# A change to a kernel

A Trainium2 kernel in raw Bass. Each change is traced through the code before it is run; then its result is given, and at the end why.

## The inputs

From the reference program:

~~~python
kernel_name = 'mk_metaformer_d4_conv_nhwc384_r4_c60a18'
~~~

The reference program's inputs, by name, type and shape:

~~~text
x: float32 [16, 16, 16, 96]
L0_conv_Wqkv: float32 [96, 288]
L0_conv_bqkv: float32 [288]
L0_conv_Wm: float32 [96, 96]
L0_conv_bm: float32 [96]
L0_conv_rel_table: float32 [49, 3]
L0_ffn_W1: float32 [384, 96]
L0_ffn_b1: float32 [384]
L0_ffn_W2: float32 [96, 384]
L0_ffn_b2: float32 [96]
L1_conv_w_qkv: float32 [96, 288]
L1_conv_w_out: float32 [96, 96]
L1_conv_b_out: float32 [96]
L1_ffn_gate_w: float32 [96, 4]
L1_ffn_gate_b: float32 [4]
L1_ffn_w1: float32 [4, 96, 384]
L1_ffn_b1: float32 [4, 384]
L1_ffn_w2: float32 [4, 384, 96]
L1_ffn_b2: float32 [4, 96]
L2_conv_w_pw1: float32 [96, 192]
L2_conv_star_scale: float32 [1]
L2_conv_star_bias: float32 [1]
L2_conv_w1: float32 [2, 8, 24, 24]
L2_conv_b1: float32 [2, 8, 24]
L2_conv_w2: float32 [2, 8, 24, 24]
L2_conv_b2: float32 [2, 8, 24]
L2_conv_w_pw2: float32 [192, 96]
L2_ffn_gate_w: float32 [96, 4]
L2_ffn_gate_b: float32 [4]
L2_ffn_w1: float32 [4, 96, 384]
L2_ffn_b1: float32 [4, 384]
L2_ffn_w2: float32 [4, 384, 96]
L2_ffn_b2: float32 [4, 96]
L3_conv_pwconv1_w: float32 [96, 192]
L3_conv_act1_scale: float32 [1]
L3_conv_act1_bias: float32 [1]
L3_conv_fc1_w: float32 [96, 24]
L3_conv_mlp_scale: float32 [1]
L3_conv_mlp_bias: float32 [1]
L3_conv_fc2_w: float32 [24, 768]
L3_conv_complex_weights: float32 [14, 8, 4, 2]
L3_conv_pwconv2_w: float32 [192, 96]
L3_ffn_gate_w: float32 [96, 4]
L3_ffn_gate_b: float32 [4]
L3_ffn_w1: float32 [4, 96, 384]
L3_ffn_b1: float32 [4, 384]
L3_ffn_w2: float32 [4, 384, 96]
L3_ffn_b2: float32 [4, 96]
~~~

## The kernel

This version passes the check below. Parts that the changes do not touch are left out, as marked.

~~~python
import numpy as np
import concourse.bass as bass
from concourse import mybir
from contextlib import ExitStack
F32 = mybir.dt.float32
F32R = mybir.dt.float32r
ALU = mybir.AluOpType
ACT = mybir.ActivationFunctionType
AX = mybir.AxisListType
P = 128
IMGS, HW, C = 16, 16, 96
TOK = IMGS * HW * HW
TILES = TOK // P
GT = 4
GROUPS = TILES // GT
GTOK = GT * P
HEADS, DH = 3, 32
# ... lines 18 to 22 left out
WF = HW // 2 + 1
FR = HW * WF
# ... lines 25 to 35 left out
def program(nc, a, out):
    ctx = ExitStack()
    with ctx:
        def sb(name, shape, dt=F32):
            return ctx.enter_context(nc.sbuf_tensor(name, shape, dt))
        def sem(name):
            return ctx.enter_context(nc.semaphore(name))
        PS = ctx.enter_context(nc.psum_tensor("PS", [P, 8, 512], F32))
        def bank(i, n=512, rows=P):
            return PS[0:rows, i, 0:n]
# ... lines 46 to 72 left out
        SC = sb("SC", [P, HEADS, GT, 64])
# ... lines 74 to 77 left out
        rc = sb("rc", [P, HEADS * GT])
# ... lines 79 to 110 left out
        H = [sb(f"H{i}", [P, CK, GTOK]) for i in range(2)]
# ... lines 112 to 115 left out
        cg = sb("cg", [P, GT, EXP, EXP])
        ce = sb("ce", [P, GT, EXP, EXP])
        rk = sb("rk", [P, GT, EXP])
        me = sb("me", [P, GT, EXP])
        s1 = sb("s1", [P, GT])
# ... lines 121 to 131 stand in the diff
        BB = [sb(f"BB{i}", [P, BL // 2]) for i in range(2)]
        hflat = [H[i][:, :, :].rearrange("p a b -> p (a b)") for i in range(2)]
        WID = (2 * P, MED)
        R, HH = ([hflat[0][:, o:o + GT * w].rearrange("p (t m) -> p t m", t=GT) for w in WID] for o in (0, 1024))
        XP = [hflat[0][:, o:o + 1152].rearrange("p (q i f) -> p q i f", q=4, i=2) for o in (2048, 3200)]
        O1 = hflat[0][:, 4352:4352 + 1152].rearrange("p (q n) -> p q n", q=4)
        Z = hflat[1][:, 4608:4608 + 1152].rearrange("p (q n) -> p q n", q=4)
# ... lines 139 to 146 stand in the diff
        FX = hflat[0][:, CH * FT * P:CH * FT * P + FT * C].rearrange("p (t c) -> p t c", t=FT)
        FT_BANKS = (slice(0, 2), slice(5, 7))
        YH = hflat[0][:, 0:CH * FT * P].rearrange("p (c n) -> p c n", c=CH)
        EH = hflat[0][0:49, 0:16 * P].rearrange("p (j n) -> p j n", j=16)
        cwx = sb("cwx", [112, 2 * NF])
        RB = sb("RB", [112, FR])
        CW = sb("CW", [NF, 3 * FR])
        CWS = sb("CWS", [P, 3 * FR], F32R)
# ... lines 155 to 168 left out
        MA = hflat[1][0:C, 0:1152].rearrange("p (q r n) -> p q r n", q=4, r=2)
        MB = hflat[1][0:C, 1152:2304].rearrange("p (q r n) -> p q r n", q=4, r=2)
        xin, x_first, watt, wffn, wmoe, wfft = (sem(n) for n in ("xin", "x_first", "watt", "wffn", "wmoe", "wfft"))
        ms_p, ms_v, ones_v, split_v = (sem(n) for n in ("ms_p", "ms_v", "ones_v", "split_v"))
        bias_pe, bias_v = sem("bias_pe"), sem("bias_v")
        wt_pe, wt_v, wm_s = sem("wt_pe"), sem("wt_v"), sem("wm_s")
        st_v, ag_p, xn_p = (sem(n) for n in ("st_v", "ag_p", "xn_p"))
        tp_pe, hi_a, lo_v, xt_used = (sem(n) for n in ("tp_pe", "hi_a", "lo_v", "xt_used"))
# ... lines 177 to 184 stand in the diff
        fst_v, fag_p, fxn_p = (sem(n) for n in ("fst_v", "fag_p", "fxn_p"))
        cl_v, ge_a, fd_pe, y2_v = (sem(n) for n in ("cl_v", "ge_a", "fd_pe", "y2_v"))
        up_pe, gelu_a, dn_pe, gate_v, gexp_p, comb_v = (
            sem(n) for n in ("up_pe", "gelu_a", "dn_pe", "gate_v", "gexp_p", "comb_v"))
        part_v = sem("part_v")
        h_pe, r_a, sq_a, h_v, dft_pe, xf_a, m1_pe, o1_a, m2_pe, z_a = (
            sem(n) for n in ("h_pe", "r_a", "sq_a", "h_v", "dft_pe", "xf_a", "m1_pe", "o1_a", "m2_pe", "z_a"))
        c_v, zx_p, o_v, pp_pe, ps_a, id_pe = (sem(n) for n in ("c_v", "zx_p", "o_v", "pp_pe", "ps_a", "id_pe"))
        cw_pe, cw_a, w_pe, prod_v, y_p, pool_v, f1_pe, rt_a, rt_v, f2_pe, rt_pe, rt_x, le_a = (
# ... lines 194 to 200 stand in the diff
        AB = 8
        NWFFT = 4 + 2 + 4 + 5 + 2 * (8 + 4) + 5
        BY_IMAGE = (0, 2, 1, 3)
        DB, PB, IB = ((3, 5, 4, 6), (6, 5, 4, 0)), ((0, 1), (2, 1)), (2, 3)
        def xt(g, t):
# ... lines 206 to 216 left out
        def has(g, n, least=0, most=GROUPS - 1):
            return not isinstance(g, int) or least <= g + n <= most
        def after(eng, s, value):
            if not (isinstance(value, int) and value <= 0):
                eng.wait_ge(s, value)
        def attention_walk(eng, body):
            walk(eng, body, -2, 1, 4, GROUPS - 1)
        def moe_walk(eng, body):
            walk(eng, body, -1, 1, 4, GROUPS - 1)
        def mixer_walk(eng, body):
            walk(eng, body, -1, 1, 4, GROUPS - 1)
        PREPS = {0: 7, 2: 9, 3: 9, 4: 9, 5: 9, 6: 9, 7: 7}
        EPS = {0: EPS_C, 2: EPS_C, 3: EPS_T, 4: EPS_C, 5: EPS_T, 6: EPS_C, 7: EPS_T}
        def eps_of(phase, n):
            return EPS[phase + 1] if isinstance(n, int) and n >= GROUPS else EPS[phase]
        @block.sync
        def _(sp):
            with nc.allow_non_contiguous_dma(reason="small weights"):
                n = TILES // 4
                for i in range(4):
                    sp.dma_start(X[:, i * n * C:(i + 1) * n * C].rearrange("p (i c) -> p i c", c=C),
                                 a["x"][i * n * P:(i + 1) * n * P, :].rearrange("(i p) c -> p i c", p=P))\
                      .then_inc(xin if i else x_first, 16)
                sp.dma_start(w1raw[:], a["L0_ffn_W1"].rearrange("(c p) i -> p c i", p=P)).then_inc(wffn, 16)
                sp.dma_start(w2raw[:], a["L0_ffn_W2"]).then_inc(wffn, 16)
                sp.dma_start(b1c[:], a["L0_ffn_b1"].rearrange("(c p) -> p c", p=P)).then_inc(wffn, 16)
                sp.dma_start(b2bc[:], a["L0_ffn_b2"].partition_broadcast(P)).then_inc(wffn, 16)
                for i, nm in enumerate(("L1_ffn", "L2_ffn", "L3_ffn")):
                    sp.wait_ge(split_v, (4, EW[0] + 2, EW[1] + 2)[i])
                    sp.dma_start(raw[0:C, :].rearrange("c (e h) -> c e h", e=EXP),
                                 a[nm + "_w1"].rearrange("e c h -> c e h")).then_inc(wm_s, 16)
                    sp.dma_start(raw[C:C + 1, :], a[nm + "_b1"].rearrange("(a e) h -> a (e h)", a=1)).then_inc(wm_s, 16)
                    if i > 0:
                        continue
                    for x, nx in enumerate(("L1_ffn", "L2_ffn", "L3_ffn")):
                        sp.dma_start(GWr[x][0:C, :], a[nx + "_gate_w"]).then_inc(wmoe, 16)
                        sp.dma_start(GWr[x][C:C + 1, :], a[nx + "_gate_b"].rearrange("(a n) -> a n", a=1)).then_inc(wmoe, 16)
                        sp.dma_start(B2[x][:].rearrange("p e d -> p (e d)"),
                                     a[nx + "_b2"].rearrange("e d -> (e d)").partition_broadcast(P))\
                            .then_inc(wmoe, 16)
# ... lines 257 to 263 stand in the diff
                        w2 = a["L2_conv_w_pw2" if l == 0 else "L3_conv_pwconv2_w"]
                        if l == 0:
                            sp.dma_start(PWr[l][:].rearrange("i (b k) -> i b k", b=BL)[:, :, 0:BK],
                                         a[f"{nc_}_{w}"].rearrange("i (b k) -> i b k", b=BL)).then_inc(wfft, 16)
                            for b in range(4):
                                sp.dma_start(PO[l][b * BR:b * BR + BK, :, :],
# ... lines 270 to 276 stand in the diff
                    for l in range(2):
                        w, b = a[f"L2_conv_w{l + 1}"], a[f"L2_conv_b{l + 1}"]
                        for k in range(2):
                            for r in range(2):
                                for o in range(2):
                                    rows, cols = (slice(64 * x + BR * k, 64 * x + BR * k + BK) for x in (r, o))
                                    sp.dma_start(BW[l][rows, :, cols],
                                                 w[int(r != o)].rearrange("(q k) i o -> k i q o", k=2)[k]).then_inc(wfft, 16)
                                sp.dma_start(BB[l][64 * r + BR * k:64 * r + BR * k + BK, :],
                                             b[r].rearrange("(q k) i -> k i q", k=2)[k]).then_inc(wfft, 16)
                    sp.dma_start(cwx[:], a["L3_conv_complex_weights"].rearrange("h w f r -> (h w) (f r)")).then_inc(wfft, 16)
                    sp.dma_start(fc1[:], a["L3_conv_fc1_w"]).then_inc(wfft, 16)
                    sp.dma_start(fc2[:], a["L3_conv_fc2_w"]).then_inc(wfft, 16)
                    sp.dma_start(msb[:, 0:1], a["L3_conv_mlp_scale"].partition_broadcast(24)).then_inc(wfft, 16)
                    sp.dma_start(msb[:, 1:2], a["L3_conv_mlp_bias"].partition_broadcast(24)).then_inc(wfft, 16)
            for g in range(GROUPS):
                sp.wait_ge(xu[7], g + 1)
                sp.dma_start(out[g * GTOK:(g + 1) * GTOK, :].rearrange("(i p) c -> p i c", p=P),
                             X[:, g * GT * C:(g + 1) * GT * C].rearrange("p (i c) -> p i c", c=C)).then_inc(stored, 16)
            sp.wait_ge(stored, 16 * GROUPS)
        @block.gpsimd
        def _(pool):
# ... lines 299 to 302 left out
            def normalise(m, eps, n, have, part, x, xn, turned, done):
                def rows(v):
                    return v[:, 0:n].unsqueeze(2).to_broadcast([P, n, C])
# ... lines 306 to 311 left out
                pool.tensor_tensor(mdif[:, 0:n], mdif[:, 0:n], mdif[:, 0:n], ALU.mult)
                pool.tensor_scalar(mean[:, 0:n], msum[:, 0:n], 0.5, None, ALU.mult)
                pool.tensor_scalar(m2[:, 0:n], m2[:, 0:n], 1.0 / C, eps, ALU.mult, ALU.add).then_inc(part, 1)
                pool.wait_ge(part, 6 * m + 2)
                pool.tensor_tensor(ve[:, 0:n], mdif[:, 0:n], quarter[:, 0:n], ALU.mult).then_inc(part, 1)
# ... lines 317 to 323 left out
                pool.tensor_tensor(xn, xn, rows(rs), ALU.mult).then_inc(done, 1)
            def prep(phase, k, n):
                x = xg(n - GROUPS if isinstance(n, int) and n >= GROUPS else n)
                normalise(8 * k + n, eps_of(phase, n), GT, st_v, ag_p, x, XN[:], tp_pe, xn_p)
            def attention(phase, k):
# ... lines 329 to 334 stand in the diff
                    if has(g, 0):
                        pool.wait_ge(gate_v, NGV * (8 * e + g) + 4)
                        pool.tensor_tensor(ex[:, :, :].rearrange("p t e -> p (t e)"), euler[:],
                                           dl[:, :, :].rearrange("p t e -> p (t e)"), ALU.pow).then_inc(gexp_p, 1)
                    if has(g, 2, 2, PREPS[phase]):
                        prep(phase, k, g + 2)
                    if has(g, 0):
                        b, n = 8 * e + g, 3 * (8 * e + g)
                        pool.wait_ge(gate_v, NGV * b + NGV)
                        pool.tensor_tensor(GB, G[:].unsqueeze(3).to_broadcast([P, GT, EXP, C]),
                                           B2[e][:].unsqueeze(1).to_broadcast([P, GT, EXP, C]), ALU.mult).then_inc(gb_p, 1)
                        pool.wait_ge(gb_p, n + 1)
                        pool.tensor_tensor(GB[:, :, 0:2, :], GB[:, :, 0:2, :], GB[:, :, 2:4, :], ALU.add).then_inc(gb_p, 1)
                        pool.wait_ge(gb_p, n + 2)
                        pool.tensor_tensor(GB[:, :, 0, :], GB[:, :, 0, :], GB[:, :, 1, :], ALU.add).then_inc(gb_p, 1)
                        pool.wait_ge(gb_p, n + 3)
                        pool.wait_ge(comb_v, 4 * b + 4)
                        x = xg(g).rearrange("p (t c) -> p t c", t=GT)
                        pool.tensor_tensor(x, x, GB[:, :, 0, :], ALU.add).then_inc(xu[phase], 1)
# ... lines 354 to 360 left out
                            .then_inc(zx_p, 1)
                if has(g, 3, 2, PREPS[4]):
                    prep(4, 3, g + 3)
            def mixer3(g, p):
                if has(g, 0):
# ... lines 366 to 372 stand in the diff
            prep(0, 0, 0)
            prep(0, 0, 1)
            for i in range(2):
                ins = pool.memset(PA[i], 0.0)
            ins.then_inc(ms_p, 1)
            for i in range(2):
                pool.memset(BW[i][:], 0.0)
                pool.memset(BB[i][:], 0.0)
            pool.memset(PO[0][:], 0.0)
            pool.memset(PWr[0][:], 0.0).then_inc(ms_p, 1)
            pool.memset(PF[:], 0.0).then_inc(ms_p, 1)
            attention(0, 0)
            for q in range(FG):
                normalise(q, EPS_T, FT, fst_v, fag_p, X[:, q * FT * C:(q + 1) * FT * C], FX, ft_pe, fxn_p)
            prep(2, 1, 0)
            prep(2, 1, 1)
            attention(2, 1)
            pool.wait_ge(wmoe, 16 * 12)
            moe(3, 2, 0)
            mixer_walk(pool, mixer2)
            moe(5, 4, 1)
            mixer_walk(pool, mixer3)
            moe(7, 6, 2)
        @block.scalar
        def _(act):
            with nc.allow_non_contiguous_dma(reason="small weights"):
                act.dma_start(ident[:], a["k_ident"]).then_inc(watt, 16)
                act.dma_start(raw[0:C, 0:3 * C], a["L0_conv_Wqkv"]).then_inc(watt, 16)
# ... lines 401 to 411 left out
            def prep_hi(m, p):
                act.wait_ge(tp_pe, m + 1)
                after(act, xt_used, m - 1)
                act.activation(XH[p][0:C, :], TB, ACT.Copy).then_inc(hi_a, 1)
            def ffn_hi(q):
                act.wait_ge(ft_pe, q + 1)
                act.activation(FH[0:C, :].rearrange("p (u n) -> p u n", u=2), PS[0:C, FT_BANKS[min(q, 1)], 0:3 * P], ACT.Copy)\
                   .then_inc(fh_a, 1)
            def attention(phase, ka):
                bs = 32 if ka == 0 else 64
                def body(g, p):
                    n, m = 8 * ka + g, 8 * ka + g
                    if ka == 0 and isinstance(g, int) and g == GROUPS - 1:
# ... lines 425 to 431 stand in the diff
                    if has(g, 0) and ka == 1:
                        after(act, pv_pe, n)
                        for h in range(2):
                            act.wait_ge(ptp_pe, 3 * g + h + 1)
                            act.activation(PT[:, h, :], bank(h), ACT.Copy).then_inc(pt_a, 1)
                    if has(g, 1) and ka == 1:
                        act.wait_ge(sub_v, n + 2)
                        act.activation(SC[:, :, :, 0:bs], SC[:, :, :, 0:bs], ACT.Exp).then_inc(exp_a, 1)
                    if has(g, 0):
                        act.wait_ge(pv_pe, n + 1)
                        after(act, wo_pe, n)
                        act.activation(OT[0:C, :], bank(6, 512, C), ACT.Copy).then_inc(ot_a, 1)
                    if has(g, 2):
                        act.wait_ge(q_pe, n + 3)
                        after(act, s_pe, n + 2)
                        act.activation(qT[0:C, :], bank(0, 512, C), ACT.Copy, scale=QSCALE).then_inc(q_a, 1)
                        act.wait_ge(k_pe, n + 3)
                        for h in range(HEADS):
                            rows = slice(h * DH, (h + 1) * DH)
                            ins = act.activation(kT[rows, h, :], PS[rows, 1, :], ACT.Copy)
                        ins.then_inc(k_a, 1)
                    if has(g, 1) and ka == 0:
                        act.wait_ge(sub_v, n + 2)
                        act.activation(SC[:, :, :, 0:bs], SC[:, :, :, 0:bs], ACT.Exp).then_inc(exp_a, 1)
                    if has(g, 1):
                        act.wait_ge(xt_used, m + 2)
                        act.activation(V[:].rearrange("p t c -> p (t c)"), bank(2, GT * C), ACT.Copy).then_inc(v_a, 1)
                    if has(g, 3, 2, PREPS[phase]):
# ... lines 460 to 482 left out
            def moe(phase, k, e):
                def gelus(b, p, lo, hi):
                    for c in range(lo, hi):
                        act.wait_ge(up_pe, CK * b + c + 1)
                        after(act, dn_pe, 4 * b - 4)
                        act.activation(H[p][:, c, :], bank(c % 4), ACT.Gelu).then_inc(gelu_a, 1)
# ... lines 489 to 496 left out
            def mix_relu(kc, k, g):
# ... lines 498 to 500 left out
                for i in range(2):
# ... lines 502 to 504 left out
                    act.activation(R[kc][:, ts, :], bank(4 + i, 2 * WID[kc]).rearrange("p (t m) -> p t m", t=2), ACT.Relu)\
                       .then_inc(r_a, 1)
                    if kc == 1:
                        act.wait_ge(r_a, 2 * s + i + 1)
                        act.activation(R[kc][:, ts, :], R[kc][:, ts, :], ACT.Square).then_inc(sq_a, 1)
            def mix_spectrum(kc, g, p):
                s = 8 * kc + g + 1
                for n, j in enumerate(BY_IMAGE):
                    c, i = j // 2, j % 2
                    act.wait_ge(dft_pe, 4 * s + n + 1)
                    if kc == 0:
# ... lines 516 to 518 left out
                    if kc == 0:
                        for h in range(2):
                            for r in range(2):
                                ins = act.activation(XP[1 - p][64 * r:64 * r + 64, 2 * c + h, i, :],
                                                     PS[64 * h:64 * h + 64, DB[kc][j], r * FR:(r + 1) * FR], ACT.Copy)
                        ins.then_inc(xf_a, 1)
                    else:
                        act.activation(XF[1 - p][:, c, :, i, :],
                                       bank(DB[kc][j], 2 * FR, C).rearrange("p (r f) -> p r f", r=2), ACT.Copy).then_inc(xf_a, 1)
            def mix_out(kc, g):
                s = 8 * kc + g
# ... lines 530 to 536 stand in the diff
                        act.wait_ge(m1_pe, 4 * g + j + 1)
                        after(act, m2_pe, 4 * g)
                        act.activation(O1[:, j, :], bank(j, 2 * FR), ACT.Relu, bias=BB[0][:, j:j + 1]).then_inc(o1_a, 1)
                if has(g, 1):
                    mix_relu(0, 3, g)
                if has(g, 0):
                    for j in range(4):
                        act.wait_ge(m2_pe, 4 * g + j + 1)
                        after(act, o_v, 4 * g)
                        act.activation(Z[:, j, :], bank((6, 0, 1, 2)[j], 2 * FR), ACT.Identity, bias=BB[1][:, j:j + 1])\
# ... lines 547 to 556 left out
            def routing_relu(i):
                act.wait_ge(f1_pe, i + 1)
                act.activation(hr[:], TB[0:24, 0:2], ACT.Relu, scale=1.0 / (HW * HW)).then_inc(rt_a, 1)
# ... lines 560 to 596 left out
        def _(dve):
# ... lines 598 to 604 left out
            def prep_stats(m, n, prev, this):
                if isinstance(n, int) and n >= GROUPS:
                    dve.wait_ge(this, n - GROUPS + 1)
# ... lines 608 to 629 left out
            def ffn_lo(q):
                dve.wait_ge(fh_a, q + 1)
                dve.tensor_tensor(FL[0:C, :].rearrange("p (u n) -> p u n", u=2), PS[0:C, FT_BANKS[min(q, 1)], 0:3 * P],
                                  FH[0:C, :].bitcast(F32).rearrange("p (u n) -> p u n", u=2), ALU.subtract)\
                   .then_inc(fl_v, 1)
            def attention(phase, ka, prev):
                bs = 32 if ka == 0 else 64
                scv = SC[:, :, :, 0:bs].rearrange("p h t j -> p (h t) j")
                upd = xu[phase]
                def body(g, p):
                    n, m = 8 * ka + g, 8 * ka + g
                    prep = has(g, 3, 2, PREPS[phase])
                    if prep:
                        prep_stats(m + 3, g + 3, prev, upd)
                    if has(g, 1) and ka == 0:
                        dve.wait_ge(s_pe, n + 2)
                        after(dve, tr_v, g + 1)
                        for q in range(P // bs):
                            rows = slice(q * bs, (q + 1) * bs)
                            S = PS[rows, 3:6, :].rearrange("p h (t j) -> p h t j", t=GT)[:, :, :, rows]
                            ins = dve.tensor_tensor(SC[rows, :, :, 0:bs], S,
                                                    BI[rows, :, :].unsqueeze(2).to_broadcast([bs, HEADS, GT, bs]), ALU.add)
# ... lines 652 to 658 stand in the diff
                    if has(g, 0) and ka == 1:
                        dve.wait_ge(ptp_pe, 3 * g + 3)
                        after(dve, pv_pe, n)
                        dve.tensor_copy(PT[:, 2, :], bank(2)).then_inc(pt_v, 1)
                    if has(g, 1):
# ... lines 664 to 666 left out
                        dve.tensor_reduce(mx[:], scv, AX.X, ALU.max).then_inc(mx_v, 1)
                        dve.wait_ge(mx_v, n + 2)
                        dve.tensor_tensor(scv, scv, mx[:].unsqueeze(2).to_broadcast([P, HEADS * GT, bs]), ALU.subtract)\
                           .then_inc(sub_v, 1)
                    if has(g, 1):
                        dve.wait_ge(exp_a, n + 2)
                        dve.tensor_reduce(sm[:], scv, AX.X, ALU.add).then_inc(sum_v, 1)
                        dve.wait_ge(sum_v, n + 2)
                        dve.reciprocal(rc[:], sm[:]).then_inc(rcp_v, 1)
                        dve.wait_ge(rcp_v, n + 2)
                        if ka == 1:
                            after(dve, ptp_pe, 3 * g + 3)
                            for q in range(P // bs):
                                rows = slice(q * bs, (q + 1) * bs)
                                ins = dve.tensor_tensor(PF[rows, :, :, rows], SC[rows, :, :, 0:bs],
                                                        rc[rows].rearrange("p (h t) -> p h t", h=HEADS).unsqueeze(3)
# ... lines 683 to 691 stand in the diff
                                ins = dve.transpose(PA[1 - p][rows, :, :].rearrange("p h (t j) -> p (h t) j", t=GT)[:, :, rows],
                                                    scv[rows])
                            ins.then_inc(tr_v, 1)
                    if prep:
                        prep_lo(m + 3, 1 - p)
                    if has(g, 0):
                        dve.wait_ge(wo_pe, n + 1)
                        dve.tensor_tensor(xg(g), xg(g), bank(6, GT * C), ALU.add).then_inc(upd, 1)
                    if ka == 0 and isinstance(g, int):
# ... lines 701 to 708 left out
                    if ka == 1 and isinstance(g, int):
# ... lines 710 to 740 left out
            dve.tensor_tensor(BI[:], BI[:], bm1[:].unsqueeze(1).to_broadcast([P, HEADS, 32]), ALU.add).then_inc(bias_v, 1)
# ... lines 742 to 744 left out
            dve.tensor_copy(w1t[:], bank(1, HID, C)).then_inc(wt_v, 1)
            dve.wait_ge(wt_pe, 2)
            dve.tensor_copy(w2t[:], bank(2, CH * C).rearrange("p (c o) -> p c o", c=CH)).then_inc(wt_v, 1)
# ... lines 748 to 754 left out
            dve.tensor_scalar(gmean[:, 0:FG], bank(3, FG), 1.0 / (gs1 * C), None, ALU.mult)
            dve.tensor_scalar(gmean[:, 8:8 + FG], bank(4, FG), 1.0 / (gs2 * HID), None, ALU.mult).then_inc(wt_v, 1)
# ... lines 757 to 768 left out
                                               ALU.is_gt, ALU.subtract)
            ins.then_inc(wt_v, 1)
            def expert_weights(i):
                if i == 0:
                    dve.wait_ge(wmoe, 16 * 12)
# ... lines 774 to 780 stand in the diff
                dve.wait_ge(wfft, 16 * NWFFT)
                for i in range(2):
                    halves(PWh[i][:], PWl[i][:], PWr[i][:], MW + 3 * i)
                    dve.tensor_scalar(BW[i][64:P, :, 0:64], BW[i][64:P, :, 0:64], -1.0, None, ALU.mult).then_inc(split_v, 1)
            dve.wait_ge(ms_p, 4)
            attention(0, 0, (xin, 16 * 3))
            dve.wait_ge(xu[0], GROUPS)
            dve.wait_ge(ms_p, 6)
            def second_scale(r):
                dve.wait_ge(g2_pe, 2 * r + 2)
                dve.tensor_scalar(qe[:, 1:2], PS[:, 7, 384:385], QEPS, None, ALU.add).then_inc(qs2_v, 1)
                dve.wait_ge(qs2_v, 3 * r + 1)
                dve.reciprocal(qr[:, 1:2], qe[:, 1:2])
                dve.tensor_scalar(ql[:, 1, 0:1], qe[:, 1:2], QCLIP / QB, None, ALU.mult)
                dve.tensor_scalar(ql[:, 1, 1:2], qe[:, 1:2], -QCLIP / QB, None, ALU.mult).then_inc(qs2_v, 1)
                dve.wait_ge(qs2_v, 3 * r + 2)
                dve.tensor_scalar(qs[:, 1:2], qr[:, 1:2], QB, None, ALU.mult).then_inc(qs2_v, 1)
            for q in range(-1, FG + 1):
                r, first, output = q - 1, 0 <= q + 1 < FG, 0 <= q < FG
                for j in range(6):
# ... lines 801 to 804 left out
                    if r >= 0 and j == 2:
                        dve.wait_ge(g2_pe, 2 * r + 1)
                        dve.tensor_reduce(gmx[:, 1:2], PS[0:1, 7, 256:256 + P], AX.X, ALU.max).then_inc(gm2_v, 1)
# ... lines 808 to 813 left out
                if r >= 0:
# ... lines 815 to 817 left out
                    dve.scalar_tensor_tensor(x6(r), Y2[:], qs[:, 1:2], x6(r), ALU.mult, ALU.add).then_inc(xu[1], 1)
                if q + 3 < FG:
                    ffn_stats(q + 3)
                if first:
                    dve.wait_ge(g1_pe, 2 * (q + 1) + 1)
                    dve.tensor_reduce(gmx[:, 0:1], PS[0:1, 7, 0:P], AX.X, ALU.max).then_inc(gm1_v, 1)
                    dve.wait_ge(g1_pe, 2 * (q + 1) + 2)
                    dve.tensor_scalar(qe[:, 0:1], PS[:, 7, P:P + 1], QEPS, None, ALU.add).then_inc(qs1_v, 1)
# ... lines 826 to 828 left out
                    dve.tensor_scalar(ql[:, 0, 1:2], qe[:, 0:1], -QCLIP / QB, None, ALU.mult).then_inc(qs1_v, 1)
                    dve.wait_ge(qs1_v, 3 * (q + 1) + 2)
                    after(dve, ge_a, 3 * (q + 1))
                    dve.tensor_scalar(qs[:, 0:1], qr[:, 0:1], QB, None, ALU.mult).then_inc(qs1_v, 1)
# ... lines 833 to 837 left out
                if output:
                    after(dve, xu[1], q)
                    for u in range(2):
                        dve.wait_ge(fd_pe, 2 * q + u + 1)
                        dve.tensor_tensor(Y2[:, 3 * u:3 * u + 3, :], bank(3 + u, 3 * C).rearrange("p (t c) -> p t c", t=3),
                                          b2bc[:].unsqueeze(1).to_broadcast([P, 3, C]), ALU.add).then_inc(y2_v, 1)
# ... lines 844 to 851 left out
            def gating_head(b, m):
                dve.wait_ge(xt_used, m + 1)
                dve.tensor_copy(gs[:].rearrange("p t e -> p (t e)"), bank(6, GT * 2 * EXP)).then_inc(gate_v, 1)
# ... lines 855 to 860 left out
                dve.tensor_tensor(dl[:], sc, smx[:].unsqueeze(2).to_broadcast([P, GT, EXP]), ALU.subtract).then_inc(gate_v, 1)
            def gating_tail(b):
# ... lines 863 to 877 left out
                dve.scalar_tensor_tensor(me[:], rk[:], 2.0, ex[:], ALU.is_lt, ALU.mult).then_inc(gate_v, 1)
# ... lines 879 to 881 left out
                dve.scalar_tensor_tensor(s1[:], s0[:], 1e-9, s1[:], ALU.mult, ALU.add).then_inc(gate_v, 1)
# ... lines 883 to 885 left out
                dve.tensor_tensor(G[:], me[:], s0[:].unsqueeze(2).to_broadcast([P, GT, EXP]), ALU.mult).then_inc(gate_v, 1)
                dve.wait_ge(gate_v, NGV * b + 13)
            def combine(b, g, t):
                dve.wait_ge(dn_pe, 4 * b + t + 1)
# ... lines 890 to 917 left out
            def mix_h(kc, g):
                s = 8 * kc + g + 1
                after(dve, dft_pe, 4 * s)
                for i in range(2):
                    ts = slice(2 * i, 2 * i + 2)
                    if kc == 0:
                        dve.wait_ge(r_a, 2 * s + i + 1)
                        dve.tensor_tensor(R[kc][:, ts, :], R[kc][:, ts, :], R[kc][:, ts, :], ALU.mult).then_inc(sq_v, 1)
# ... lines 926 to 928 left out
                    dve.tensor_scalar(HH[kc][:, ts, :], R[kc][:, ts, :], SBc[kc][:, 0:1], SBc[kc][:, 1:2], ALU.mult, ALU.add)\
                       .then_inc(h_v, 1)
            def mix_x(kc, g, upd):
                dve.wait_ge(id_pe, 8 * kc + g + 1)
                dve.tensor_tensor(xg(g), xg(g), bank(IB[kc], GT * C), ALU.add).then_inc(upd, 1)
            def mixer2(g, p):
# ... lines 935 to 938 left out
                if has(g, 0):
                    after(dve, pp_pe, 2 * g)
                    for j in range(4):
                        c, h = j // 2, j % 2
                        dve.wait_ge(z_a, 4 * g + j + 1)
                        dve.tensor_scalar(CL[:, j, :], Z[:, j, :], LAMBDA, -LAMBDA, ALU.min, ALU.max).then_inc(c_v, 1)
# ... lines 945 to 951 stand in the diff
                if prep:
                    prep_lo(m + 2, p)
                if has(g, 3, 2, PREPS[4]):
                    prep_stats(m + 3, g + 3, xu[3], xu[4])
                if has(g, 0):
# ... lines 957 to 962 stand in the diff
                dve.wait_ge(rt_a, 2 * i + 2)
                dve.tensor_scalar(hh[:], hq[:], msb[:, 0:1], msb[:, 1:2], ALU.mult, ALU.add).then_inc(rt_v, 1)
                dve.wait_ge(f2_pe, i + 1)
                L = TB[:, 16:16 + 4 * NF].rearrange("p (f c i) -> p f c i", f=NF, c=2)
                dve.tensor_reduce(lmx[:], L.rearrange("p f c i -> p c i f"), AX.X, ALU.max).then_inc(rt_v, 1)
                dve.wait_ge(rt_v, 5 * i + 2)
                dve.tensor_tensor(lg[:], L, lmx[:].unsqueeze(1).to_broadcast([C, NF, 2, 2]), ALU.subtract).then_inc(rt_v, 1)
# ... lines 970 to 975 left out
                dve.tensor_tensor(RTm[:].rearrange("p c i f -> p f c i"), le[:],
                                  lrc[:].unsqueeze(1).to_broadcast([C, NF, 2, 2]), ALU.mult).then_inc(rt_m, 1)
# ... lines 978 to 990 left out
            def mixer3(g, p):
# ... lines 992 to 997 left out
                if has(g, 0):
                    for n, j in enumerate(BY_IMAGE):
# ... lines 1000 to 1002 left out
                        W = bank(j, 3 * FR, C).rearrange("p (r f) -> p r f", r=3)
# ... lines 1004 to 1006 left out
                        dve.tensor_tensor(MA[:, j, :, :], XF[p][:, c, :, i, :], W[:, 0:1, :].to_broadcast([C, 2, FR]), ALU.mult)\
                           .then_inc(prod_v, 1)
                        dve.tensor_tensor(MB[:, j, 0, :], XF[p][:, c, 1, i, :], W[:, 1, :], ALU.mult).then_inc(prod_v, 1)
                        dve.tensor_tensor(MB[:, j, 1, :], XF[p][:, c, 0, i, :], W[:, 2, :], ALU.mult).then_inc(prod_v, 1)
# ... lines 1011 to 1013 left out
                    prep_stats(m + 3, g + 3, xu[5], xu[6])
                if has(g, 2, 2):
                    routing(g + 2)
                if has(g, 0):
# ... lines 1018 to 1023 stand in the diff
        def _(pe):
            def three(o, wh, wl, xh, xl):
                pe.matmul(o, wh, xh, start=True, stop=False)
                pe.matmul(o, wh, xl, start=False, stop=False)
# ... lines 1028 to 1039 left out
            def weight_sums():
                pe.wait_ge(wt_v, 3)
                pe.matmul(PS[:, 3, 0:FG], onesf[0:C, :], gsum[0:C, 0:FG], start=True, stop=True)
                pe.matmul(PS[:, 4, 0:FG], onesf[:], gsum2[:, 0:FG], start=True, stop=True).then_inc(wt_pe, 1)
                pe.wait_ge(wt_v, 5)
            def ffn_turn(q):
                pe.wait_ge(fxn_p, q + 1)
                after(pe, fl_v, q)
                for t in range(FT):
                    ins = pe.transpose(PS[0:C, FT_BANKS[min(q, 1)].start + t // 3, (t % 3) * P:(t % 3 + 1) * P], FX[:, t, :], ident[:])
                ins.then_inc(ft_pe, 1)
            def attention(phase, ka):
                wh, wl = WAh[ka], WAl[ka]
                def body(g, p):
                    n, m = 8 * ka + g, 8 * ka + g
                    more = has(g, 1)
                    if ka == 0 and isinstance(g, int) and g == GROUPS - 1:
                        pe.wait_ge(q_a, GROUPS)
                        pe.wait_ge(k_a, GROUPS)
# ... lines 1059 to 1061 left out
                    if more:
                        pe.wait_ge(q_a, n + 2)
                        pe.wait_ge(k_a, n + 2)
                        for t in range(GT):
                            for h in range(HEADS):
                                ts = slice(t * P, (t + 1) * P)
# ... lines 1068 to 1074 stand in the diff
                            for t in range(GT):
                                ins = pe.transpose(PS[:, h, t * P:(t + 1) * P], PF[:, h, t, :], ident[:])
                            ins.then_inc(ptp_pe, 1)
                    if has(g, 0):
                        if ka == 0:
                            pe.wait_ge(tr_v, g + 1)
                        else:
                            pe.wait_ge(pt_a, 2 * g + 2)
                            pe.wait_ge(pt_v, g + 1)
                        weights = PT if ka == 1 else PA[p]
                        after(pe, xu[phase], g)
                        for t in range(GT):
                            for h in range(HEADS):
                                rows = slice(h * DH, (h + 1) * DH)
                                o = PS[rows, 6, t * P:(t + 1) * P]
# ... lines 1090 to 1092 left out
                        ins.then_inc(pv_pe, 1)
                    if has(g, 2):
                        xh, xl = XH[p], XL[p]
                        pe.wait_ge(lo_v, m + 3)
                        three(bank(0, 512, C), wh[:, 0:C], wl[:, 0:C], xh[:], xl[:]).then_inc(q_pe, 1)
                        three(bank(1, 512, C), wh[:, C:2 * C], wl[:, C:2 * C], xh[:], xl[:]).then_inc(k_pe, 1)
                    if ka == 0 and isinstance(g, int) and g == -2:
                        weight_sums()
                    if more:
                        xh, xl = XH[1 - p], XL[1 - p]
                        for t in range(GT):
                            ts = slice(t * P, (t + 1) * P)
                            ins = three(PS[:, 2, t * C:(t + 1) * C], xh[:, ts], xl[:, ts], wh[:, 2 * C:], wl[:, 2 * C:])
# ... lines 1106 to 1108 left out
                    if has(g, 0):
                        pe.wait_ge(ot_a, n + 1)
# ... lines 1111 to 1113 left out
                        ins.then_inc(wo_pe, 1)
# ... lines 1115 to 1135 left out
            pe.wait_ge(xu[0], GROUPS)
# ... lines 1137 to 1142 left out
            def second_max(r):
                pe.wait_ge(gm2_v, 2 * r + 1)
                pe.wait_ge(qs1_v, 3 * min(r + 1, FG - 1) + 1)
                pe.transpose(PS[0:1, 7, 256:256 + P], am1[:, 1:2], ident[:]).then_inc(g2_pe, 1)
            def second_scale(r):
                pe.wait_ge(gm2_v, 2 * r + 2)
                pe.matmul(PS[:, 7, 384:385], onesf[0:1, :], gmx[:, 1:2], start=True, stop=True).then_inc(g2_pe, 1)
            for q in range(-1, FG + 1):
                r = q - 1
                for j in range(6):
                    if q + 1 < FG and q + 1 >= 0:
# ... lines 1154 to 1159 left out
                        pe.matmul(bank(j % 3, 3 * P), w, FL[:, us], start=False, stop=True).then_inc(fu_pe, 1)
# ... lines 1161 to 1166 left out
                if 0 <= q + 1 < FG:
                    pe.wait_ge(gm1_v, 2 * (q + 1) + 1)
                    after(pe, qs2_v, 3 * (q - 1) + 1)
                    pe.transpose(PS[0:1, 7, 0:P], am1[:, 0:1], ident[:]).then_inc(g1_pe, 1)
# ... lines 1171 to 1174 left out
                if 0 <= q + 1 < FG:
                    pe.wait_ge(gm1_v, 2 * (q + 1) + 2)
                    pe.matmul(PS[:, 7, P:P + 1], onesf[0:1, :], gmx[:, 0:1], start=True, stop=True).then_inc(g1_pe, 1)
# ... lines 1178 to 1184 left out
            def moe(phase, k, e, busy):
                def up(b, p, lo, hi):
                    for c in range(lo, hi):
                        if isinstance(b, int) and b == 8 * e and c == busy:
                            pe.wait_ge(xu[phase - 1], GROUPS)
                        after(pe, gelu_a, CK * b + c - 3)
                        cs = slice(c * P, (c + 1) * P)
                        three(bank(c % 4), M1h[e][:, cs], M1l[e][:, cs], XH[p][:], XL[p][:]).then_inc(up_pe, 1)
# ... lines 1193 to 1199 left out
                def down(b, g, p, t):
# ... lines 1201 to 1209 left out
                    ins.then_inc(dn_pe, 1)
                def body(g, p):
# ... lines 1212 to 1221 left out
                    if has(g, 1):
                        if isinstance(g, int) and g == -1:
                            pe.wait_ge(xu[phase - 1], GROUPS)
# ... lines 1225 to 1228 left out
            def mix_h(kc, k, g, p):
                m = 8 * k + g
                pe.wait_ge(lo_v, m + 2)
                for t in range(GT):
                    ts = slice(t * P, (t + 1) * P)
                    ins = three(PS[:, 4 + t // 2, (t % 2) * WID[kc]:(t % 2 + 1) * WID[kc]], XH[1 - p][0:C, ts], XL[1 - p][0:C, ts],
                                PWh[kc][:], PWl[kc][:])
# ... lines 1236 to 1238 left out
            def mix_dft(kc, g):
                s = 8 * kc + g + 1
                for j in BY_IMAGE:
                    c, i = j // 2, j % 2
                    pe.wait_ge(h_v, 2 * s + i + 1)
                    if kc == 0 and j == 3:
                        after(pe, z_a, 4 * g + 1)
                    if kc == 1 and j == 3:
                        after(pe, prod_v, 12 * g + 3)
                    for kk in range(2):
                        w = WID[kc] // 2
                        ins = pe.matmul(bank(DB[kc][j], 2 * FR, w), HH[kc][:, 2 * i + kk, c * w:(c + 1) * w], FDFT[:, kk, :],
# ... lines 1251 to 1262 stand in the diff
                s = 8 * kc + g
                for i in range(2):
                    pe.wait_ge(ps_a, 2 * s + i + 1)
                    for kk in range(2):
                        t = 2 * i + kk
                        for n in range(3):
                            ins = pe.matmul(PS[:, IB[kc], t * C:(t + 1) * C], GDFT[:, n, kk * P:(kk + 1) * P],
                                            PSs[:, i, n * C:(n + 1) * C], start=n == 0, stop=n == 2)
                ins.then_inc(id_pe, 1)
            def block_mlp(w, src, banks, done, g=0):
                for j in range(4):
                    if banks[j] == IB[0] and w == 0:
                        after(pe, xu[4], g)
                    pe.matmul(bank(banks[j], 2 * FR), BW[w][:, j, :], src[:, j], start=True, stop=True).then_inc(done, 1)
# ... lines 1277 to 1293 left out
            pe.wait_ge(xu[3], GROUPS)
# ... lines 1295 to 1298 left out
            pe.wait_ge(xu[5], GROUPS)
            cwv = cwx[:].rearrange("p (f r) -> p f r", r=2)
            for j in range(3):
                pe.matmul(bank(j, FR, NF), cwv[:, :, min(j, 1)], RB[:], start=True, stop=True).then_inc(cw_pe, 1)
# ... lines 1303 to 1313 left out
            def route_turn(i):
                pe.wait_ge(rt_m, i + 1)
# ... lines 1316 to 1324 left out
            def mixer3(g, p):
# ... lines 1326 to 1329 left out
                if has(g, 0):
                    pe.wait_ge(rt_x, g + 1)
                    pe.wait_ge(xf_a, 32 + 4 * g + 4)
                    for j in BY_IMAGE:
# ... lines 1334 to 1337 left out
                        pe.matmul(bank(j, 3 * FR, C), RT[p][:, j, :], CWS[:], start=True, stop=True).then_inc(w_pe, 1)
# ... lines 1339 to 1355 left out
def shape_constants():
# ... lines 1357 to 1359 left out
    same = ((i[:, None] % 32) // 16 == col[None, :] // 16).astype(np.float64)
# ... lines 1361 to 1376 left out
    def cubic(old, new):
# ... lines 1378 to 1381 left out
        for o in (-1, 0, 1, 2):
            t = np.abs(fr - o)
            w1 = ((A + 2) * t - (A + 3)) * t * t + 1
            w2 = A * (((t - 5) * t + 8) * t - 4)
# ... lines 1386 to 1403 left out
~~~

## The check

Each version is built for the chip and then run in the instruction-level simulator with its race detector on. The run must end, and the outputs must be finite and agree with the reference within bounds. A version can fail by a data race, a semaphore race, a deadlock, NaN or inf, wrong values, a read of memory that it has not written, or a refusal by the build. The simulator fills memory that was never written with NaN and refuses most reads of bytes that still belong to an earlier tile.

## Change 1, to the kernel above

~~~diff
--- before.py
+++ after.py
@@ -121,11 +121,11 @@
         s0 = sb("s0", [P, GT])
         G = sb("G", [P, GT, EXP])
         FDFT = sb("FDFT", [P, 2, 2 * FR])
-        GDFT = sb("GDFT", [C, 3, HW * HW])
+        GDFT = sb("GDFT", [P, 3, HW * HW])
         PWr = [sb(f"PWr{i}", [C, w]) for i, w in enumerate((2 * P, MED))]
         PWh = [sb(f"PWh{i}", [C, w], F32R) for i, w in enumerate((2 * P, MED))]
         PWl = [sb(f"PWl{i}", [C, w], F32R) for i, w in enumerate((2 * P, MED))]
-        PO = [sb(f"PO{i}", [k, 2, C]) for i, k in enumerate((P, C))]
+        PO = [sb(f"PO{i}", [P, 2, C]) for i in range(2)]
         SBc = [sb(f"SBc{i}", [P, 2]) for i in range(2)]
         BL, BK, BR = 8, 24, 32
         BW = [sb(f"BW{i}", [P, BL // 2, P]) for i in range(2)]
@@ -139,8 +139,8 @@
         CL = hflat[1][:, 0:1152].rearrange("p (q n) -> p q n", q=4)
         ZX = hflat[1][:, 1152:2304].rearrange("p (q n) -> p q n", q=4)
         XF = [hflat[0][0:C, o:o + 1152].rearrange("p (c r i f) -> p c r i f", c=2, r=2, i=2) for o in (2048, 3200)]
-        OU = [hflat[1][0:k, 2304:2304 + 1152].rearrange("p (c i n) -> p c i n", c=2, i=2) for k in (P, C)]
-        PSs = hflat[1][0:C, 3456:3456 + 576].rearrange("p (i n) -> p i n", i=2)
+        OU = hflat[1][:, 2304:2304 + 1152].rearrange("p (c i n) -> p c i n", c=2, i=2)
+        PSs = hflat[1][:, 3456:3456 + 576].rearrange("p (i n) -> p i n", i=2)
         PA = [hflat[1][:, o:o + HEADS * GTOK].rearrange("p (h t) -> p h t", h=HEADS) for o in (3072, 4608)]
         kT = hflat[0][:, 4608:4608 + HEADS * GTOK].rearrange("p (h t) -> p h t", h=HEADS)
         Y1 = [hflat[1][:, o:o + CH * FT * P].rearrange("p (c n) -> p c n", c=CH) for o in (0, CH * FT * P)]
@@ -177,8 +177,8 @@
         xu = [sem(f"x_updated{i}") for i in range(8)]
         q_pe, k_pe, q_a, k_a, v_a, s_pe, sc_r, sc_a, mx_v, sub_v, exp_a = (
             sem(n) for n in ("q_pe", "k_pe", "q_a", "k_a", "v_a", "s_pe", "sc_r", "sc_a", "mx_v", "sub_v", "exp_a"))
-        ptp_pe, pt_a, pt_v, tr_v, pv_pe, sum_v, rcp_v, nrm_v, ot_a, wo_pe = (
-            sem(n) for n in ("ptp_pe", "pt_a", "pt_v", "tr_v", "pv_pe", "sum_v", "rcp_v", "nrm_v", "ot_a", "wo_pe"))
+        ptp_pe, pt_a, pt_v, tr_v, pv_pe, sum_v, rcp_v, nrm_p, nrm_v, ot_a, wo_pe = (
+            sem(n) for n in ("ptp_pe", "pt_a", "pt_v", "tr_v", "pv_pe", "sum_v", "rcp_v", "nrm_p", "nrm_v", "ot_a", "wo_pe"))
         ft_pe, fh_a, fl_v, fu_pe, y1_a, ab_v, gm1_v, gm2_v, g1_pe, g2_pe = (
             sem(n) for n in ("ft_pe", "fh_a", "fl_v", "fu_pe", "y1_a", "ab_v", "gm1_v", "gm2_v", "g1_pe", "g2_pe"))
         qs1_v, qs2_v = sem("qs1_v"), sem("qs2_v")
@@ -194,7 +194,7 @@
             sem(n) for n in ("cw_pe", "cw_a", "w_pe", "prod_v", "y_p", "pool_v", "f1_pe", "rt_a", "rt_v", "f2_pe",
                              "rt_pe", "rt_x", "le_a"))
         cw_v, rt_h, sq_v = sem("cw_v"), sem("rt_h"), sem("sq_v")
-        stored, rt_m, gb_p = (sem(n) for n in ("stored", "rt_m", "gb_p"))
+        stored, rt_m, gb_p, pad_v = (sem(n) for n in ("stored", "rt_m", "gb_p", "pad_v"))
         block = ctx.enter_context(nc.Block())
         EW, MW = (4, 14, 18), 8
         NGV = 13
@@ -257,7 +257,7 @@
                         sp.dma_start(M2[x][:], a[nx + "_w2"].rearrange("e (c p) d -> p (e c) d", p=P)).then_inc(wmoe, 16)
                     sp.dma_start(tie[:], a["k_tie"]).then_inc(wfft, 16)
                     sp.dma_start(FDFT[:], a["k_dft"]).then_inc(wfft, 16)
-                    sp.dma_start(GDFT[:], a["k_idft"]).then_inc(wfft, 16)
+                    sp.dma_start(GDFT[0:C], a["k_idft"]).then_inc(wfft, 16)
                     sp.dma_start(RB[:], a["k_bicubic"]).then_inc(wfft, 16)
                     sp.wait_ge(ms_p, 5)
                     for l, (w, nc_) in enumerate((("w_pw1", "L2_conv"), ("pwconv1_w", "L3_conv"))):
@@ -270,7 +270,7 @@
                                              w2.rearrange("(c b k) o -> b k c o", c=2, b=4)[b]).then_inc(wfft, 16)
                         else:
                             sp.dma_start(PWr[l][:], a[f"{nc_}_{w}"]).then_inc(wfft, 16)
-                            sp.dma_start(PO[l][:], w2.rearrange("(k p) c -> p k c", p=C)).then_inc(wfft, 16)
+                            sp.dma_start(PO[l][0:C], w2.rearrange("(k p) c -> p k c", p=C)).then_inc(wfft, 16)
                         sc, bi = ("star_scale", "star_bias") if l == 0 else ("act1_scale", "act1_bias")
                         sp.dma_start(SBc[l][:, 0:1], a[f"{nc_}_{sc}"].partition_broadcast(P)).then_inc(wfft, 16)
                         sp.dma_start(SBc[l][:, 1:2], a[f"{nc_}_{bi}"].partition_broadcast(P)).then_inc(wfft, 16)
@@ -329,6 +329,11 @@
                 def body(g, p):
                     if has(g, 3, 2, PREPS[phase]):
                         prep(phase, k, g + 3)
+                    if has(g, 1) and phase == 0:
+                        pool.wait_ge(rcp_v, g + 2)
+                        scv = SC[:, :, :, 0:32].rearrange("p h t j -> p (h t) j")
+                        pool.tensor_tensor(scv, scv, rc[:].unsqueeze(2).to_broadcast([P, HEADS * GT, 32]), ALU.mult)\
+                            .then_inc(nrm_p, 1)
                 attention_walk(pool, body)
             def moe(phase, k, e):
                 def body(g, p):
@@ -366,7 +371,7 @@
                     for n, j in enumerate(BY_IMAGE):
                         pool.wait_ge(prod_v, 3 * (4 * g + n) + 3)
                         pool.wait_ge(pp_pe, 16 + 2 * g)
-                        pool.tensor_tensor(OU[1][:, j // 2, j % 2, :], MA[:, j, :, :].rearrange("p r n -> p (r n)"),
+                        pool.tensor_tensor(OU[0:C, j // 2, j % 2, :], MA[:, j, :, :].rearrange("p r n -> p (r n)"),
                                            MB[:, j, :, :].rearrange("p r n -> p (r n)"), ALU.add).then_inc(y_p, 1)
                 if has(g, 3, 2, PREPS[6]):
                     prep(6, 5, g + 3)
@@ -425,7 +430,7 @@
                         ffn_hi(0)
                     if has(g, 1) and ka == 1:
                         act.wait_ge(s_pe, n + 2)
-                        after(act, nrm_v, n + 1)
+                        after(act, nrm_v, g + 1)
                         rows = slice(0, bs)
                         S = PS[rows, 3:6, :].rearrange("p h (t j) -> p h t j", t=GT)[:, :, :, rows]
                         act.activation(SC[rows, :, :, 0:bs], S, ACT.Copy).then_inc(sc_a, 1)
@@ -530,7 +535,7 @@
                 for i in range(2):
                     act.wait_ge(pp_pe, 2 * s + i + 1)
                     after(act, id_pe, s)
-                    act.activation(PSs[:, i, :], bank(PB[kc][i], 3 * C, C), ACT.Copy).then_inc(ps_a, 1)
+                    act.activation(PSs[0:C, i, :], bank(PB[kc][i], 3 * C, C), ACT.Copy).then_inc(ps_a, 1)
             def mixer2(g, p):
                 if has(g, 0):
                     for j in range(4):
@@ -652,7 +657,7 @@
                         ins.then_inc(sc_r, 1)
                     if has(g, 1) and ka == 1:
                         dve.wait_ge(s_pe, n + 2)
-                        after(dve, nrm_v, n + 1)
+                        after(dve, nrm_v, g + 1)
                         rows = slice(bs, P)
                         S = PS[rows, 3:6, :].rearrange("p h (t j) -> p h t j", t=GT)[:, :, :, rows]
                         dve.tensor_copy(SC[rows, :, :, 0:bs], S).then_inc(sc_r, 1)
@@ -683,9 +688,7 @@
                                                         .to_broadcast([bs, HEADS, GT, bs]), ALU.mult)
                             ins.then_inc(nrm_v, 1)
                         else:
-                            dve.tensor_tensor(scv, scv, rc[:].unsqueeze(2).to_broadcast([P, HEADS * GT, bs]), ALU.mult)\
-                               .then_inc(nrm_v, 1)
-                            dve.wait_ge(nrm_v, n + 2)
+                            dve.wait_ge(nrm_p, g + 2)
                             after(dve, pv_pe, g)
                             for q in range(P // bs):
                                 rows = slice(q * bs, (q + 1) * bs)
@@ -774,7 +777,14 @@
                 dve.wait_ge(wm_s, 32 * (i + 1))
                 halves(M1h[i][:], M1l[i][:], raw[:], EW[i])
                 halves(GW[i][:, 0:EXP], GW[i][:, EXP:], GWr[i][:], EW[i] + 2)
+            def zero_rows(e, buffers):
+                dve.wait_ge(dn_pe, 4 * GROUPS * (e + 1))
+                for b in buffers:
+                    ins = dve.memset(b[C:P], 0.0)
+                ins.then_inc(pad_v, 1)
             def mixer_weights():
+                dve.memset(PO[1][C:P], 0.0)
+                dve.memset(GDFT[C:P], 0.0)
                 for i in range(2):
                     dve.memset(RT[i][:].rearrange("p q c -> p (q c)").bitcast(F32), 0.0)
                 dve.memset(CWS[:].bitcast(F32), 0.0)
@@ -945,7 +955,7 @@
                         dve.wait_ge(c_v, 4 * g + j + 1)
                         dve.wait_ge(zx_p, 4 * g + j + 1)
                         for r in range(2):
-                            ins = dve.tensor_tensor(OU[0][64 * h:64 * h + 64, c, :, r * FR:(r + 1) * FR],
+                            ins = dve.tensor_tensor(OU[64 * h:64 * h + 64, c, :, r * FR:(r + 1) * FR],
                                                     ZX[64 * r:64 * r + 64, j, :].rearrange("p (i f) -> p i f", i=2),
                                                     CL[64 * r:64 * r + 64, j, :].rearrange("p (i f) -> p i f", i=2), ALU.subtract)
                         ins.then_inc(o_v, 1)
@@ -957,6 +967,7 @@
                     mix_x(0, g, xu[4])
                 if isinstance(g, int) and g == 5:
                     expert_weights(2)
+            zero_rows(0, [PSs])
             mixer_walk(dve, mixer2)
             moe(5, 4, 1, pool_next=True)
             def routing(i):
@@ -1018,6 +1029,7 @@
                     mix_x(1, g, xu[6])
                 if has(g, 2, 2):
                     routing_out(g + 2, p)
+            zero_rows(1, [OU, PSs])
             mixer_walk(dve, mixer3)
             moe(7, 6, 2)
         @block.tensor
@@ -1068,7 +1080,7 @@
                                 ins = pe.matmul(PS[:, 3 + h, ts], qT[:, ts], kT[:, h, ts], start=True, stop=True)
                         ins.then_inc(s_pe, 1)
                     if has(g, 0) and ka == 1:
-                        pe.wait_ge(nrm_v, n + 1)
+                        pe.wait_ge(nrm_v, g + 1)
                         pe.wait_ge(q_a, n + 2 if more else n + 1)
                         pe.wait_ge(k_a, n + 2 if more else n + 1)
                         for h in range(HEADS):
@@ -1251,12 +1263,14 @@
                                         start=kk == 0, stop=kk == 1)
                     ins.then_inc(dft_pe, 1)
             def mix_channels(kc, g):
+                if isinstance(g, int) and g == 0:
+                    pe.wait_ge(pad_v, kc + 1)
                 for i in range(2):
                     if kc == 1:
                         pe.wait_ge(y_p, 4 * g + 2 * i + 2)
                     for n in range(3):
                         for c in range(2):
-                            ins = pe.matmul(PS[0:C, PB[kc][i], n * C:(n + 1) * C], OU[kc][:, c, i, n * C:(n + 1) * C],
+                            ins = pe.matmul(PS[0:C, PB[kc][i], n * C:(n + 1) * C], OU[:, c, i, n * C:(n + 1) * C],
                                             PO[kc][:, c, :], start=c == 0, stop=c == 1)
                     ins.then_inc(pp_pe, 1)
             def mix_tokens(kc, g):
~~~

### Trace

1. The diff in order.
- GDFT, PO[1], OU[1] and PSs grow from 96 to 128 rows; OU becomes one view.
- New semaphores nrm_p and pad_v.
- The DMAs into GDFT and PO[1] are narrowed to rows 0:C.
- Pool gains the softmax multiply of phase 0 on SC and rc.
- Pool's OU write and ACT's PSs write are narrowed to 0:C.
- ACT, DVE and PE waits on nrm_v change from n+1 to g+1.
- DVE drops its multiply and waits on nrm_p.
- zero_rows and two memsets in mixer_weights are new.
- The DVE writes OU[64h:...].
- zero_rows is called before both mixer walks.
- PE waits on pad_v at g == 0 and reads OU with 128 rows.

2. Sizes. TOK = 4096, TILES = 32, GROUPS = 8. Bytes per partition of GDFT (3·256·4) and PO (2·96·4) do not change with the row count, and OU and PSs are views. No space growth. Two semaphores are added; the Trainium skill gives 256 per core, and the printed names stay well below that.

3. Pool multiply, counts. `has(g, 1)` holds for g = -1..6. At g = -1 Pool waits rcp_v ≥ 1, writes, nrm_p = 1; the DVE waits nrm_p ≥ 1. At g = 3: rcp_v ≥ 5, nrm_p = 5, DVE waits 5. At g = 6: rcp_v ≥ 8, nrm_p = 8, DVE waits 8. Every trip matches, and only Pool increments nrm_p.

4. Is SC safe between engines? ACT's Exp raises exp_a, the DVE waits for it, reduces (sum_v), waits, takes the reciprocal (rcp_v). Pool starts after rcp_v, so both the Exp and the reduction are complete. The transposes read SC after nrm_p. The next SC write, the DVE bias add, has `after(dve, tr_v, g + 1)`, behind those transposes. rc is next written by the DVE after it has waited for nrm_p. Each edge has a wait.

5. Operand legality. scv is [P, 12, 32] of SBUF with inner step 1; h and t merge because h steps 4·64 and t steps 64. rc broadcasts over 32. All are fp32 in SBUF; GPSIMD is barred from PSUM. Each Q7 core works on its own 16 partitions, and the operation crosses none.

6. Can Pool's place in the body deadlock? Pool runs `prep(phase, k, g + 3)` before the multiply of index g+1. That prep needs st_v from prep_stats, which the DVE issues at the head of the same body g, before its wait on nrm_p. It also needs XN free, meaning the transposes of index g+2, which PE performs in body g-1. PE body g-1 needs tr_v ≥ g (DVE body g-2), xu ≥ g-1 (DVE body g-2), lo_v for index g+1 (DVE body g-2), and ot_a(g-1), which ACT issues ahead of its Exp in body g-1. Nothing there depends on DVE body g beyond its first lines. The exact place of the PE turn is in left-out lines, but the DVE has already waited for that turn through the prep_lo of index g+2, before body g. No cycle appears.

7. Renumbered nrm_v. Phase 0 no longer increments it; ka == 1 increments once per g = -1..6, giving 1..8. PE at g = 0 waits 1, at g = 7 waits 8: index g is normalised. ACT and DVE at body g write SC for index g+1 and wait for nrm_v ≥ g+1, so index g has been read; at g = -1 the value 0 is skipped. Does ACT's first SC write of phase 2 now race with phase 0? ACT waits s_pe ≥ 9, and PE reaches that matmul only after `pe.wait_ge(xu[0], GROUPS)`. The DVE raises xu[0] to 8 at g = 7, after the last transposes at g = 6, which follow the last Pool multiply. Closed.

8. Who writes rows 96..127 of the widened matmul operands? GDFT and PO[1]: the memsets in mixer_weights, disjoint in partitions from the DMAs into 0:C. PO[0] is cleared whole by Pool as before. PSs: zero_rows(0) before mixer2, again zero_rows(1) before mixer3. OU: for kc = 0 the DVE writes 64h..64h+63 for h = 0, 1, all 128 rows; for kc = 1 zero_rows(1) writes 96:128 and Pool writes 0:96. All operands are finite, and the extra rows contribute zero for kc = 1 and for GDFT against PSs.

9. Are those rows kept? PSs is columns 3456..4031 of hflat[1], OU 2304..3455, CL/MA 0..1151, ZX/MB 1152..2303, Z 4608..5759. None overlaps PSs or OU. moe 5 overwrites them by Gelu, which is why the second call exists, and that call covers both views.

10. Does the memset collide with the expert's H[1]? zero_rows waits `dn_pe ≥ 4*GROUPS*(e+1)`: 32 for e = 0, 64 for e = 1. Those are all the down matmuls of that expert, and each follows the Gelu writes it reads. PE matmuls complete in program order, so mixer2's earlier OU and PSs reads are done at 64 too. The DVE's combine at b = 7 or 15, t = 3 already waits for the same value, so no new blocking is added. ACT's and Pool's mixer writes to these views touch only rows 0:96, hence disjoint bytes.

11. PE side. At g == 0 mix_channels waits pad_v ≥ 1 or ≥ 2, ahead of its first OU read, and mix_tokens of that group comes later since it needs ps_a, which needs pp_pe. pad_v is raised by the last memset, and VectorE is strict FIFO. The mixer_weights memsets lie ahead of split_v increments that PE needs through the split weights; the call site is left out, but MW = 8 places its splits before EW[1] = 14. g = 0 must be a Python int: the walk has start arguments -1 and 1, and tests such as `g == -1`, `g == 5` and `g == GROUPS - 1` indicate peeled ends. The walk itself is left out; the printed arguments put 0 in the peel.

12. Next expert writing H[1] while mixer matmuls read rows 96..127: the old code read rows 0..95 of the same views in the same matmuls, and Gelu writes all rows, so whichever wait ordered rows 0..95 orders the same instructions for the rest.

13. Shapes. Start partition 96 with 32 rows is one quadrant. OU[:, c, i, 96 columns] against PO[kc][:, c, :] has K = 128 on both, output 96 rows. GDFT[:, n, 128 columns] against PSs[:, i, 96 columns] also has K = 128. ACT's [96, 288] output matches its bank view.

14. Weighing. No certain fault was found. The riskiest new access is Pool's in-place multiply on SC; `pool.wait_ge(rcp_v, g + 2)` and `dve.wait_ge(nrm_p, g + 2)` close it. Second is PE's read of PSs rows 96..127, closed by the pad_v wait. What remains open is only in left-out lines, and the forecast is a pass.

Verdict before the run: it passes the check (chance of passing: 88 in 100).

### Result

The version passed the check.

## Why change 1 passed

A near version failed with a data race:

~~~text
RaceCondition: Serialization hazard (Pool instruction with Q7 core 6 writing SBUF partitions 96-111 then Pool instruction with Q7 core 0 writing SBUF partitions 96-111): the earlier instruction is Pool instruction #37 and engine Pool is only synchronized with Pool instructions through #29 when the current instruction issues; two Q7 cores both reading, or both writing, the same 16 SBUF partitions at the same time can corrupt data and hang the Pool engine (seen on trn2 hardware). Make the Pool engine wait for the earlier instruction's completion before it issues the current one.
Earlier instruction:
I-190 :  PL Memset out=[dt.float32@PO0_set:[[192, 128], [1, 192]]] mode=Const constant=0 
[cut]
~~~

From that version to this one (the hunks that bear on the fault; 4 others are left out):

~~~diff
--- before.py
+++ after.py
@@ -385,6 +385,4 @@
                 pool.memset(BB[i][:], 0.0)
             pool.memset(PO[0][:], 0.0)
-            pool.memset(PO[1][C:P], 0.0)
-            pool.memset(GDFT[C:P], 0.0)
             pool.memset(PWr[0][:], 0.0).then_inc(ms_p, 1)
             pool.memset(PF[:], 0.0).then_inc(ms_p, 1)
@@ -397,11 +395,6 @@
             pool.wait_ge(wmoe, 16 * 12)
             moe(3, 2, 0)
-            pool.wait_ge(dn_pe, 4 * GROUPS)
-            pool.memset(PSs[C:P], 0.0).then_inc(pad_p, 1)
             mixer_walk(pool, mixer2)
             moe(5, 4, 1)
-            pool.wait_ge(dn_pe, 2 * 4 * GROUPS)
-            pool.memset(OU[C:P], 0.0)
-            pool.memset(PSs[C:P], 0.0).then_inc(pad_p, 1)
             mixer_walk(pool, mixer3)
             moe(7, 6, 2)
@@ -785,5 +778,12 @@
                 halves(M1h[i][:], M1l[i][:], raw[:], EW[i])
                 halves(GW[i][:, 0:EXP], GW[i][:, EXP:], GWr[i][:], EW[i] + 2)
+            def zero_rows(e, buffers):
+                dve.wait_ge(dn_pe, 4 * GROUPS * (e + 1))
+                for b in buffers:
+                    ins = dve.memset(b[C:P], 0.0)
+                ins.then_inc(pad_v, 1)
             def mixer_weights():
+                dve.memset(PO[1][C:P], 0.0)
+                dve.memset(GDFT[C:P], 0.0)
                 for i in range(2):
                     dve.memset(RT[i][:].rearrange("p q c -> p (q c)").bitcast(F32), 0.0)
~~~

The easiest place to break was not the softmax multiply but the clearing of padding rows 96 to 127. The passing version clears them on the Vector engine: `dve.memset(PO[1][C:P], 0.0)`, `dve.memset(GDFT[C:P], 0.0)` and `zero_rows`.

The near version did this on Pool. There `pool.memset(PO[0][:], 0.0)` covers 128 partitions from start 0, so Q7 core 6 writes 96-111. Next came `pool.memset(PO[1][C:P], 0.0)`, which starts at 96. Cores are counted from the operand's start partition, so core 0 writes 96-111, with no wait between them.

The message names I-190, the memset of PO0, as the earlier instruction. The later one is cut off and is likely the PO[1] memset. Its rule decides the case: two Q7 cores writing the same 16 partitions need a completion wait. The Trainium skill's GPSIMD page agrees that consecutive Pool instructions are no barrier between cores.

In the passing version the printed Pool operands this change adds or narrows start at partition 0: `scv`, and `OU[0:C, ...]`. So do the remaining startup memsets. `pool.wait_ge(rcp_v, g + 2)` and `dve.wait_ge(nrm_p, g + 2)` order the new multiply.

On a chip. No chip run of this version is shown, and a pass in the simulator leaves that open.

The trace in hindsight. The forecast was right. Steps 3, 4, 5 and 8 carried it: the nrm_p counts of 1 to 8, the SC ordering, and every padding row written before its read. The hazard the near run shows was missed. Step 5 checked Q7 partitions only for the multiply, and step 8 named the memsets without weighing their engine or start partition 96.

Step 12 is false in "the old code read rows 0..95 of the same views in the same matmuls": for kc = 0 the old `OU` view had k = P, so those matmuls already read 128 rows of OU.

Steps 6 and 11 leaned on left-out lines: the PE turn, the mixer_weights call site and the walk. The pass settles them for the simulator.

To carry over. When rows C:P are cleared or written apart from the rest, check which engine does it: on Pool a start at partition 96 gives 96-111 to core 0, which needs a wait after a full-height Pool write there by core 6.
